# Earlier first-layernorm statistics in the attention loop, and a new hand-off of weighed expert rows from Vector to Scalar before the scatter-add

A Trainium2 kernel in raw Bass, reviewed for correctness before it was run.

## The reference

~~~python
import numpy as np
import jax
import jax.numpy as jnp
def _softmax(x, axis=-1):
    return jax.nn.softmax(x, axis=axis)
def _gelu(x):
    return jax.nn.gelu(x, approximate=True)
def _silu(x):
    return jax.nn.silu(x)
def _sigmoid(x):
    return jax.nn.sigmoid(x)
def _layernorm(x, axis=-1, eps=1e-05):
    m = jnp.mean(x, axis=axis, keepdims=True)
    v = jnp.var(x, axis=axis, keepdims=True)
    return (x - m) / jnp.sqrt(v + eps)
def _scatter_add(tgt, idx, src, axis=0):
    return tgt.at[idx].add(src)
def _segment_sum(src, seg, n):
    return jax.ops.segment_sum(src, seg, n)
kernel_name = 'mk_seq_preln_d1_jaxref_r4_775e1c'
def setup_inputs(seed: int=0):
    np.random.seed(seed)
    _w = jnp.asarray
    def _L0_attn_setup():
        import jax, jax.numpy as jnp
        import numpy as np
        MAX_W, MIN_W = (120, 24)
        key = jax.random.key(seed)
        ks = jax.random.split(key, 11)
        B, S, D, H = (2, 512, 256, 16)
        hd = D // H
        s = 1.0 / float(np.sqrt(D))
        return {'x': jax.random.normal(ks[0], (B, S, D), jnp.float32), 'alpha': jnp.float32(0.1), 'Wq': jax.random.normal(ks[1], (D, D), jnp.float32) * s, 'bq': jnp.zeros((D,), jnp.float32), 'Wk': jax.random.normal(ks[2], (D, D), jnp.float32) * s, 'bk': jnp.zeros((D,), jnp.float32), 'Wv': jax.random.normal(ks[3], (D, D), jnp.float32) * s, 'bv': jnp.zeros((D,), jnp.float32), 'W_o': jax.random.normal(ks[4], (H, hd, hd), jnp.float32), 'Wfc': jax.random.normal(ks[5], (D, D), jnp.float32) * s, 'bfc': jnp.zeros((D,), jnp.float32)}
    _L0_attn_in = _L0_attn_setup()
    def _L0_ffn_setup():
        import jax, jax.numpy as jnp
        import numpy as np
        DIM = 256
        HID = 512
        OUT = 256
        NE = 8
        TOPK = 2
        def _xavier(key, shape):
            fan_in, fan_out = (shape[-2], shape[-1])
            lim = jnp.sqrt(6.0 / (fan_in + fan_out))
            return jax.random.uniform(key, shape, jnp.float32, -lim, lim)
        key = jax.random.key(seed)
        ks = jax.random.split(key, 8)
        X = jax.random.normal(ks[0], (4, 256, DIM), jnp.float32)
        W1 = _xavier(ks[1], (NE, DIM, HID))
        W3 = _xavier(ks[2], (NE, DIM, HID))
        W2 = _xavier(ks[3], (NE, HID, OUT))
        b1 = jnp.zeros((NE, HID), jnp.float32)
        b3 = jnp.zeros((NE, HID), jnp.float32)
        b2 = jnp.zeros((NE, OUT), jnp.float32)
        Wg = _xavier(ks[4], (DIM, NE))
        bg = jnp.zeros((NE,), jnp.float32)
        Wf = _xavier(ks[5], (OUT, OUT))
        bf = jnp.zeros((OUT,), jnp.float32)
        return {'X': X, 'W1': W1, 'b1': b1, 'W3': W3, 'b3': b3, 'W2': W2, 'b2': b2, 'Wg': Wg, 'bg': bg, 'Wf': Wf, 'bf': bf}
    _L0_ffn_in = _L0_ffn_setup()
    _d = {'L0_attn_x': _L0_attn_in['x'], 'L0_attn_alpha': _L0_attn_in['alpha'], 'L0_attn_Wq': _L0_attn_in['Wq'], 'L0_attn_bq': _L0_attn_in['bq'], 'L0_attn_Wk': _L0_attn_in['Wk'], 'L0_attn_bk': _L0_attn_in['bk'], 'L0_attn_Wv': _L0_attn_in['Wv'], 'L0_attn_bv': _L0_attn_in['bv'], 'L0_attn_W_o': _L0_attn_in['W_o'], 'L0_attn_Wfc': _L0_attn_in['Wfc'], 'L0_attn_bfc': _L0_attn_in['bfc'], 'L0_ffn_W1': _L0_ffn_in['W1'], 'L0_ffn_b1': _L0_ffn_in['b1'], 'L0_ffn_W3': _L0_ffn_in['W3'], 'L0_ffn_b3': _L0_ffn_in['b3'], 'L0_ffn_W2': _L0_ffn_in['W2'], 'L0_ffn_b2': _L0_ffn_in['b2'], 'L0_ffn_Wg': _L0_ffn_in['Wg'], 'L0_ffn_bg': _L0_ffn_in['bg'], 'L0_ffn_Wf': _L0_ffn_in['Wf'], 'L0_ffn_bf': _L0_ffn_in['bf']}
    _x0 = _d['L0_attn_x']
    _d['L0_attn_x'] = jax.random.normal(jax.random.fold_in(jax.random.key(seed), 1), (16, 512, 256), dtype=_x0.dtype)
    del _x0
    return _d
def reference(L0_attn_x, L0_attn_alpha, L0_attn_Wq, L0_attn_bq, L0_attn_Wk, L0_attn_bk, L0_attn_Wv, L0_attn_bv, L0_attn_W_o, L0_attn_Wfc, L0_attn_bfc, L0_ffn_W1, L0_ffn_b1, L0_ffn_W3, L0_ffn_b3, L0_ffn_W2, L0_ffn_b2, L0_ffn_Wg, L0_ffn_bg, L0_ffn_Wf, L0_ffn_bf):
    def _L0_attn_ref(x, alpha, Wq, bq, Wk, bk, Wv, bv, W_o, Wfc, bfc):
        import jax, jax.numpy as jnp
        import numpy as np
        MAX_W, MIN_W = (120, 24)
        B, S, D = x.shape
        H, hd, _ = W_o.shape
        fluct = jnp.abs(x[:, -1] - x[:, -2])
        a = jax.nn.sigmoid(alpha)
        ewma_prev = fluct[0, 0]
        signal = a * fluct.mean() + (1.0 - a) * ewma_prev
        scale = jax.nn.sigmoid(signal)
        w = jnp.floor(MIN_W + (MAX_W - MIN_W) * scale).astype(jnp.int32)
        half = w // 2
        q = (x @ Wq + bq).reshape(B, S, H, hd).transpose(0, 2, 1, 3)
        k = (x @ Wk + bk).reshape(B, S, H, hd).transpose(0, 2, 1, 3)
        v = (x @ Wv + bv).reshape(B, S, H, hd).transpose(0, 2, 1, 3)
        inv_sqrt = 1.0 / float(np.sqrt(hd))
        scores = jnp.einsum('bhqd,bhkd->bhqk', q, k) * inv_sqrt
        idx = jnp.arange(S)
        band = jnp.abs(idx[:, None] - idx[None, :]) <= half
        scores = jnp.where(band[None, None], scores, -1e+30)
        attn = jax.nn.softmax(scores, axis=-1)
        out = jnp.einsum('bhqk,bhkd->bhqd', attn, v)
        out = jnp.einsum('bhqd,hdk->bhqk', out, W_o)
        out = out.transpose(0, 2, 1, 3).reshape(B, S, D)
        return out @ Wfc + bfc
    def _L0_ffn_ref(X, W1, b1, W3, b3, W2, b2, Wg, bg, Wf, bf):
        import jax, jax.numpy as jnp
        import numpy as np
        DIM = 256
        HID = 512
        OUT = 256
        NE = 8
        TOPK = 2
        def _xavier(key, shape):
            fan_in, fan_out = (shape[-2], shape[-1])
            lim = jnp.sqrt(6.0 / (fan_in + fan_out))
            return jax.random.uniform(key, shape, jnp.float32, -lim, lim)
        gating = jax.nn.softmax(X @ Wg + bg, axis=-1)
        top_k_indices = jnp.argsort(gating, axis=-1)[..., -TOPK:]
        h1 = jnp.einsum('bsd,edh->bseh', X, W1) + b1
        h3 = jnp.einsum('bsd,edh->bseh', X, W3) + b3
        h = jax.nn.silu(h1 * h3)
        expert_outputs = jnp.einsum('bseh,eho->bseo', h, W2) + b2
        topk_out = jnp.take_along_axis(expert_outputs, top_k_indices[..., None], axis=2)
        topk_w = jnp.take_along_axis(gating, top_k_indices, axis=-1)
        mixed = jnp.sum(topk_w[..., None] * topk_out, axis=2)
        return mixed @ Wf + bf
    x = L0_attn_x
    x = x + _L0_attn_ref(_layernorm(x, axis=-1), L0_attn_alpha, L0_attn_Wq, L0_attn_bq, L0_attn_Wk, L0_attn_bk, L0_attn_Wv, L0_attn_bv, L0_attn_W_o, L0_attn_Wfc, L0_attn_bfc)
    x = x + _L0_ffn_ref(_layernorm(x, axis=-1), L0_ffn_W1, L0_ffn_b1, L0_ffn_W3, L0_ffn_b3, L0_ffn_W2, L0_ffn_b2, L0_ffn_Wg, L0_ffn_bg, L0_ffn_Wf, L0_ffn_bf)
    return x
_drawn_inputs = setup_inputs
def setup_inputs(seed=0):
    import zlib
    import numpy as np
    out = dict(_drawn_inputs(seed))
    spreads = {'L0_attn_bq': (0.0, 0.1),
     'L0_attn_bk': (0.0, 0.8),
     'L0_attn_bv': (0.0, 0.1),
     'L0_attn_bfc': (0.0, 0.1),
     'L0_ffn_b1': (0.0, 0.339),
     'L0_ffn_b3': (0.0, 0.34),
     'L0_ffn_b2': (0.0, 0.1),
     'L0_ffn_bg': (0.0, 0.313),
     'L0_ffn_bf': (0.0, 0.1)}
    factors = {}
    for name, (base, spread) in spreads.items():
        noise = np.random.default_rng([zlib.crc32(name.encode()), seed]).standard_normal(out[name].shape)
        drawn = base * np.exp(spread * noise) if base else spread * noise
        out[name] = jnp.asarray(drawn.astype(out[name].dtype))
    for name, factor in factors.items():
        out[name] = (out[name] * factor).astype(out[name].dtype)
    return out
~~~

## The kernel before

This version passed the check below.

Parts that the change does not touch are left out, as marked.

~~~python
import numpy as np
import concourse.bass as bass
from concourse import mybir
from contextlib import ExitStack
F32 = mybir.dt.float32
F16 = mybir.dt.float16
BF16 = mybir.dt.bfloat16
I32 = mybir.dt.int32
U32 = mybir.dt.uint32
U16 = mybir.dt.uint16
ALU = mybir.AluOpType
ACT = mybir.ActivationFunctionType
AX = mybir.AxisListType
P = 128
B, S, D, H, HD = 16, 512, 256, 16, 16
MAX_W, MIN_W = 120, 24
HALF_MAX = MAX_W // 2
NT = S // P
NC = D // P
PAIRS = H // 2
Q = 64
NK = S // Q
ROUNDS = 2 * NK
WIN = Q + 2 * HALF_MAX
MAX_LEAD = 3
VALUE_LAG = 2
HELD = 6
EPS = 1e-5
NE, HID, TOPK = 8, 512, 2
FT = 256
NB = FT // P
MIN_TILES = 2
FILL = MIN_TILES * FT
FILL_ROWS = 512
FILLS = FILL // FILL_ROWS
KC = HID // P
TOKENS = B * S
REGION = TOKENS + FILL
META = 2 + 2 * 8
M_TOKEN, M_GATES = 0, 2
USED = META
ROW = 2 * D + META
NOWHERE = 1 << 20
NEG = -1e30
BOUND = 1.01 * float(np.sqrt(D * P))
W_TINY = 2.0 ** -30
X_SCALE = 2.0 ** 10
W_TOP = 2.0 ** 14
QK_TOP = 2.0 ** 11
M_SCALE = 2.0 ** 14
M_WQ, M_WK, M_WV, M_BQ, M_BK = range(5)
M_EB = 5
N_MAG = M_EB + 2 * NE
MAG_COLS = 32
EARLY = 4
LATE_ROUNDS = (4, 5, 7, 10, 11, 13, 14, 15)
N_MATS, MAT = 3, NC * HID
# ... lines 58 to 63 left out
def wait(eng, sem, value):
    if value <= 0:
        return
    eng.wait_ge(sem, value)
def after(eng, sem, value):
    if isinstance(value, int) and value <= 0:
        return
    eng.wait_ge(sem, value)
LEAD_BATCHES = 2
FIRST_STEP, LAST_STEP = -1, B + 1
PROMPT = B - 3
V_AT, T_AT, D_AT, QK_AT, G_AT, M_AT = (0, 1), (2, 3), (4, 5), (6, 7, 8, 9), (10, 11), (6, 13)
RANK_AT, LOGITS_AT, TURN_AT = 12, 14, 15
STAGES = (("V", 1, V_AT), ("M", 1, M_AT), ("T", 3, T_AT), ("QK", 3, QK_AT), ("D", -1, D_AT), ("G", -1, G_AT + (LOGITS_AT, TURN_AT)),
          ("R", -2, (RANK_AT,)))
GW = 32
NORM_ROUND, HIGH_ROUND = 9, 11
LOAD_ROUNDS, SQUARE_ROUNDS, SCALE_ROUNDS = (12, 13, 14), (2, 4, 5), (1, 4, 5)
def shared_bank_jobs():
    order = []
    for b in range(LEAD_BATCHES):
        order.extend(("T", b, c) for c in range(NC))
        order.extend(("QK", b, k) for k in range(4))
    for i in range(FIRST_STEP, LAST_STEP + 1):
        for n in range(ROUNDS):
            for stage, ahead, rounds in STAGES:
                if exists(i + ahead):
                    order.extend((stage, i + ahead, k) for k, at in enumerate(rounds) if at == n)
    return {job: n for n, job in enumerate(order)}
JOBS = shared_bank_jobs()
def job(stage, b, k):
    n = JOBS[(stage, b, k)]
# ... lines 96 to 118 left out
T_COUNT, T_FIRST, T_FILL, T_LAST = range(4)
def fill(nc, sp, io, kept, e, s_fill):
    at = sp.value_load(kept["table"][0:1, T_FILL, e:e + 1], min_val=e * REGION, max_val=e * REGION + TOKENS)
    for part in range(FILLS):
        sp.dma_start(io["routed"][bass.ds(at + part * FILL_ROWS, FILL_ROWS), :].rearrange("(p b) r -> p b r", p=P), kept["fill_rows"][:]).then_inc(s_fill, 16)
def build_setup(nc, io, keep):
    with ExitStack() as ctx:
        def sb(name, shape, dt=F32):
            return ctx.enter_context(nc.sbuf_tensor(name, shape, dt))
        def sem(name):
            return ctx.enter_context(nc.semaphore(name))
# ... lines 130 to 156 left out
        p_w2f = ctx.enter_context(nc.psum_tensor("p_w2f", [P, 2, KC, D], F32))
        p_set = ctx.enter_context(nc.psum_tensor("p_set", [P, 4, 512], F32))
        T_BANK, ALL_BANK, WC_BANK, BIAS_BANK = range(4)
# ... lines 160 to 169 left out
        LD, AL, REST = 7, 4, 7
        @block.sync
        def _(sp):
# ... lines 173 to 190 left out
            sp.dma_start(bv_cols[:], io["bv"]).then_inc(s_rest, 16)
            for n, dst in (("bfc", bfc_row), ("bf", keep["bf_half"])):
                sp.dma_start(dst[:], io[n].rearrange("(a n) -> a n", a=1).to_broadcast([P, D])).then_inc(s_rest, 16)
            sp.dma_start(keep["bg_row"][:], io["bg"].rearrange("(a n) -> a n", a=1).to_broadcast([P, 8])).then_inc(s_rest, 16)
# ... lines 195 to 227 left out
        def _(act):
# ... lines 229 to 240 left out
            for e in range(EARLY):
                act.wait_ge(s_wf, e + 1)
                if e >= 2:
                    act.wait_ge(s_w2f[e % 2], 16 * (e // 2))
                nc.scalar.activation(w2f[e % 2][:], p_w2f[:, e % 2], ACT.Copy).then_inc(s_wfc, 1)
                act.wait_ge(s_wfc, e + 1)
                act.dma_start(io["w2f"][e], w2f[e % 2][:].rearrange("p c d -> p (c d)")).then_inc(s_w2f[e % 2], 16)
# ... lines 248 to 407 left out
def build_attention(nc, io, keep):
    with ExitStack() as ctx:
        def sb(name, shape, dt=F32):
            return ctx.enter_context(nc.sbuf_tensor(name, shape, dt))
        def pb(name, shape, dt=F32):
            return ctx.enter_context(nc.psum_tensor(name, shape, dt))
        def sem(name):
            return ctx.enter_context(nc.semaphore(name))
# ... lines 416 to 466 left out
        mag_dram = nc.dram_tensor("mag_dram", [NE, P, N_MATS], F32, kind="Internal").ap()
        qk_dram = nc.dram_tensor("qk_dram", [2, 2, NC, 2, 3, Q, S], F16, kind="Internal").ap()
# ... lines 469 to 485 left out
        STACK_DMAS, STAGE_DMAS = 4, 6
        MROW_DMAS = 4
        HALF = PAIRS // 2
        STEPS = range(FIRST_STEP, LAST_STEP + 1)
        LATE = NE - EARLY
# ... lines 491 to 493 left out
        def _(sp):
# ... lines 495 to 543 left out
            for i in STEPS:
# ... lines 545 to 554 left out
                if exists(i + 2) and i > FIRST_STEP:
                    for w in range(2):
                        stack(i + 2, 0, w)
                if stored_expert(i) is not None:
                    store_high_weights(stored_expert(i))
                if exists(i + 1):
                    store_max(i + 1, 0)
                if exists(i + 3):
                    stage(i + 3, 0)
                if stored_expert(i) is not None:
                    store_low_weights(stored_expert(i))
                if exists(i + 1):
# ... lines 567 to 569 left out
                if i == B - 1:
                    sp.wait_ge(s_wst, 16 * (2 * N_MATS + 1) * NE)
                    for part in range(2):
                        sp.dma_start(keep["w_first"][part][:], io["w_split"][0, part].rearrange("p (k c) -> p k c", k=N_MATS)).then_inc(s_mags, 16)
                    sp.dma_start(mags[:], io["w_mags"].rearrange("e p k -> p e k")).then_inc(s_mags, 16)
            sp.wait_ge(s_tab, 1)
# ... lines 576 to 579 left out
        def _(pool):
            def rstd(var, rs):
                return nc.gpsimd.tensor_tensor(rs[:], var[:], keep["neg_half"][:], ALU.pow)
            def norm(b):
                pool.wait_ge(s_mv1, b + 1)
                wait(pool, s_xn, b)
# ... lines 586 to 591 left out
            def note(b):
                words = rows[b % 3][:, :, 2 * D:ROW]
                pool.wait_ge(s_ch, b + 1)
                nc.gpsimd.tensor_copy(words[:, :, M_TOKEN:M_TOKEN + 2].bitcast(I32)[:, :, 0], keep["token"][:])
                nc.gpsimd.tensor_copy(words[:, :, M_GATES:META].bitcast(F32), gates[:]).then_inc(s_noted, 1)
                pool.drain()
                nc.gpsimd.tensor_scalar(keep["token"][:], keep["token"][:], float(S), 0.0, ALU.add, ALU.add)
# ... lines 599 to 619 left out
            for b in range(LEAD_BATCHES):
                if b:
                    norm(b)
                for k in range(4):
                    split_qk(b, k)
            norm(2)
            for i in STEPS:
                if exists(i - 1):
                    pool.wait_ge(s_att, 2 * i)
                if exists(i - 2):
                    low_rows(i - 2)
# ... lines 631 to 634 left out
                if exists(i + 3):
                    split_qk(i + 3, 0)
                if exists(i - 1):
                    second_norm(i - 1)
                if stored_expert(i) is not None:
                    low_weights(stored_expert(i), 0)
                if exists(i + 3):
                    split_qk(i + 3, 1)
                    split_qk(i + 3, 2)
                if stored_expert(i) is not None:
                    low_weights(stored_expert(i), 1)
                if exists(i + 3):
                    split_qk(i + 3, 3)
                if stored_expert(i) is not None:
                    low_weights(stored_expert(i), 2)
                if exists(i - 3) and i - 3 < PROMPT:
                    scatter(i - 3, 1)
                if exists(i):
                    pool.wait_ge(s_att, 2 * i + 1)
                if exists(i + 4):
                    norm(i + 4)
                if exists(i - 2) and i - 2 >= PROMPT:
                    for j in range(TOPK):
                        scatter(i - 2, j)
                if split_expert(i) is not None:
                    all_magnitudes(split_expert(i))
            for p in range(3):
                pool.wait_ge(s_scat[p], 16 * TOPK * NT * len(range(p, B, 3)))
        @block.scalar
        def _(act):
            def norm(b):
                act.wait_ge(s_rs1, b + 1)
                filled(act, s_full, "T", b - 1, 1)
                for t in range(NT):
                    last = nc.scalar.activation(xn[:, t, :], xt[b % HELD][:, t, :], ACT.Identity, bias=shift1[:, t:t + 1], scale=rs1[:, t:t + 1])
                last.then_inc(s_xn, 1)
# ... lines 671 to 677 left out
            def transposed_hi(b, c):
# ... lines 679 to 681 left out
                act.wait_ge(s_full[bank], full)
                nc.scalar.activation(xh[b % 2][:, c, :], p_sh[:, bank, :], ACT.Copy).then_inc(s_xh, 1)
            def scaled_qk(b, k):
                bank, _, full = job("QK", b, k)
# ... lines 686 to 692 left out
            def scaled_values(b, k):
# ... lines 694 to 697 left out
                nc.scalar.activation(v[b % 3][:, 4 * k:4 * k + 4, :, 0:HD].rearrange("p j u d -> p (j u) d"),
                                     p_sh[:, bank, :].rearrange("p (n d) -> p n d", d=HD), ACT.Copy, scale=unscale[:, 2:3]).then_inc(s_free[bank], 1)
            def exps(b, n):
                r = ROUNDS * b + n
# ... lines 702 to 707 left out
            def maxima(b, gk):
                bank, _, full = job("M", b, gk)
                act.wait_ge(s_full[bank], full)
                wait(act, s_mrow[gk], 16 * MROW_DMAS * b)
                nc.scalar.activation(m_rows[:, gk, :], p_sh[0:Q // 2, bank, 0:P], ACT.Copy, scale=-1.0 / M_SCALE).then_inc(s_free[bank], 1)
            def gate_operand(b, c):
                bank, _, full = job("G", b, c)
                act.wait_ge(s_full[bank], full)
                nc.scalar.activation(xt2[:, c, :], p_sh[:, bank, :], ACT.Copy).then_inc(s_free[bank], 1)
            def logit_rows(b):
                bank, _, full = job("G", b, 2)
                act.wait_ge(s_full[bank], full)
                nc.scalar.activation(lg_rows[:], p_sh[:, bank, 0:P], ACT.Copy).then_inc(s_free[bank], 1)
            def high_rows(b):
                act.wait_ge(s_x2n, b + 1)
                wait(act, s_scat[b % 3], 128 * (b // 3))
                nc.scalar.activation(rows[b % 3][:, :, 0:D], x2n[:], ACT.Copy).then_inc(s_hi2, 1)
            def load_late_weights():
                for n in range(LATE):
                    act.dma_start(w2_t[n], io["W2"][EARLY + n].rearrange("(c p) h -> p c h", p=P)).then_inc(s_w2, 16)
            def keep_late(h):
                act.wait_ge(s_wfp, h + 1)
                wait(act, s_w2f[h % 2], 16 * (h // 2))
                nc.scalar.activation(out_t[:, h % 2, :], p_out[:, h % 2, :], ACT.Copy).then_inc(s_wfc, 1)
                act.wait_ge(s_wfc, h + 1)
                act.dma_start(io["w2f"][EARLY + h // 2, :, S * (h % 2):S * (h % 2) + S], out_t[:, h % 2, :]).then_inc(s_w2f[h % 2], 16)
# ... lines 734 to 757 left out
            def scaled_weights(e, k):
                act.drain()
                if k == 0:
                    act.wait_ge(s_winv, e + 1)
                nc.scalar.activation(w_mat[:, k, :], w_mat[:, k, :], ACT.Copy, scale=w_inv[:, k:k + 1])
                act.drain()
                nc.scalar.activation(w_hi[:, k, :], w_mat[:, k, :], ACT.Copy).then_inc(s_whi, 1)
            def gate_exp(b):
                act.wait_ge(s_lg, b + 1)
                nc.scalar.activation(ge[:], lg[:], ACT.Exp).then_inc(s_ge, 1)
            load_late_weights()
            for b in range(LEAD_BATCHES):
                if b:
                    norm(b)
                for c in range(NC):
                    transposed_hi(b, c)
                for k in range(4):
                    scaled_qk(b, k)
            for i in STEPS:
                for n in range(ROUNDS):
                    if exists(i):
                        exps(i, n)
                    if stored_expert(i) is not None and n == SCALE_ROUNDS[0]:
                        scaled_weights(stored_expert(i), 0)
                    if exists(i - 1) and n == NORM_ROUND:
# ... lines 783 to 816 left out
        def _(dve):
# ... lines 818 to 830 left out
            def first_stats(b):
# ... lines 832 to 837 left out
                nc.vector.tensor_scalar(var1[:], mv1[:, :, 1], EPS, X_SCALE ** -2, ALU.add, ALU.mult).then_inc(s_mv1, 1)
            def norm_part_stats(b, tiles):
                dve.wait_ge(s_x[b % HELD], 16 * NT * (b // HELD + 1))
                part_stats(xt[b % HELD], st1, tiles)
# ... lines 842 to 858 left out
            def row_max(r):
                b, gk, k = r // ROUNDS, r % ROUNDS // NK, r % NK
                lo, hi, _ = window(k)
                if k == 0:
                    filled(dve, s_full, "M", b - 2, gk)
                dve.wait_ge(s_sc, r + 1)
                maxes = mx[:, b % 2, gk, 0:Q // 2].rearrange("p (e s k) -> p e s k", e=2, k=NK)[:, :, :, k]
                nc.vector.tensor_reduce(out=maxes, in_=max_buffer(r, p_max, p_exp)[:, :, 0:2 * WIN].rearrange("p e (s w) -> p e s w", s=2)[:, :, :, 0:hi - lo],
# ... lines 867 to 883 left out
            def turn_back(b, gk):
                dve.drain()
                nc.vector.transpose(att[:, gk, :], att_t).then_inc(s_att, 1)
            def residual(b, k):
                if k == 0:
# ... lines 889 to 989 left out
            for b in range(LEAD_BATCHES):
                if b:
                    norm_part_stats(b, range(NT))
                    first_stats(b)
                for c in range(NC):
                    transposed_lo(b, c)
            norm_part_stats(2, range(NT))
            first_stats(2)
            for r in range(MAX_LEAD):
                row_max(r)
            for i in STEPS:
                for n in range(ROUNDS):
                    r = max_round(i, n)
                    if r is not None:
                        row_max(r)
                    if exists(i - 1) and n == 3:
                        turn_back(i - 1, 1)
                    if exists(i + 3):
                        if n - 1 in T_AT:
                            transposed_lo(i + 3, T_AT.index(n - 1))
                    if exists(i - 2):
                        if n == 0:
# ... lines 1012 to 1016 left out
                    if exists(i - 1):
# ... lines 1018 to 1021 left out
                        if n - 1 in D_AT:
                            residual(i - 1, D_AT.index(n - 1))
                        if n == D_AT[1] + 1:
                            dve.drain()
# ... lines 1026 to 1029 left out
                            second_stats(i - 1)
                    if exists(i):
                        if n == 9:
                            take_out(i, 0)
                        if n == 10:
                            divide(i, 0)
                        if n == 11:
                            turn_back(i, 0)
                    if exists(i - 2) and n == RANK_AT + 1:
                        place(i - 2)
                    if split_expert(i) is not None and n == 12:
                        magnitudes(split_expert(i))
                    if stored_expert(i) is not None and n == 0:
                        weight_scales(stored_expert(i))
                    if exists(i + 4):
                        if n in (11, 12):
                            norm_part_stats(i + 4, range(2 * (n - 11), 2 * (n - 11) + 2))
                        if n == 14:
                            first_stats(i + 4)
            expert_tables()
            expert_scales()
            dve.drain()
        @block.tensor
        def _(pe):
            def shared(stage, b, k):
                bank, free, _ = job(stage, b, k)
                wait(pe, s_free[bank], free)
                return bank
            def transposes(stage, b, c, src, ready):
                bank = shared(stage, b, c)
                if c == 0:
                    pe.wait_ge(ready, b + 1)
                for t in range(NT):
# ... lines 1063 to 1105 left out
            def score_for_max(r):
# ... lines 1107 to 1109 left out
                wait(pe, s_mx, r - 1 if r <= ROUNDS else r)
                masked_scores(max_buffer(r, p_max, p_exp), n, qs[b % 2], ks[b % 2], 3 * HD).then_inc(s_sc, 1)
            def score_for_exp(b, n):
                if n % NK == 0:
# ... lines 1114 to 1140 left out
            def output(b, k):
# ... lines 1142 to 1144 left out
                if k == 0:
                    pe.wait_ge(s_att, 2 * b + 2)
                for t in (2 * k, 2 * k + 1):
                    for a in range(NC):
# ... lines 1149 to 1192 left out
            for i in STEPS:
                for n in range(ROUNDS):
                    r = max_round(i, n)
                    if r is not None:
                        score_for_max(r)
                    if exists(i):
                        score_for_exp(i, n)
                    r = value_round(i, n)
                    if r is not None:
                        weigh_values(r)
                    if exists(i + 1):
                        if n in V_AT:
                            values(i + 1, V_AT.index(n))
                        if n in M_AT:
                            transpose_max(i + 1, M_AT.index(n))
                    if exists(i + 3):
                        if n in T_AT:
                            transposes("T", i + 3, T_AT.index(n), xn, s_xn)
                        if n in QK_AT:
                            project(i + 3, QK_AT.index(n))
                    if exists(i - 1):
                        if n in D_AT:
                            output(i - 1, D_AT.index(n))
                        if n in G_AT:
                            transposes("G", i - 1, G_AT.index(n), x2n, s_x2n)
                        if n == LOGITS_AT:
                            gate_logits(i - 1)
# ... lines 1220 to 1223 left out
                    if i == FIRST_STEP and n in LATE_ROUNDS:
                        late_product(LATE_ROUNDS.index(n))
def build_kept(nc, ctx):
    def sb(name, shape, dt=F32):
        return ctx.enter_context(nc.sbuf_tensor(name, shape, dt))
    keep = {"ident": sb("ident", [P, P]), "ident_h": sb("ident_h", [P, P], F16), "bf_half": sb("bf_half", [P, D]),
            "runs": sb("runs", [P, NE]), "expert_row": sb("expert_row", [P, NE])}
    return keep
def build_attention_kept(nc, ctx, keep):
    def sb(name, shape, dt=F32):
        return ctx.enter_context(nc.sbuf_tensor(name, shape, dt))
# ... lines 1235 to 1261 left out
    keep["s_x"] = [ctx.enter_context(nc.semaphore(f"s_x{p}")) for p in range(HELD)]
    for name in ("s_mv1", "s_rs1", "s_xn"):
        keep[name] = ctx.enter_context(nc.semaphore(name))
def build_experts(nc, io, kept):
    with ExitStack() as ctx:
        def sb(name, shape, dt=F32):
            return ctx.enter_context(nc.sbuf_tensor(name, shape, dt))
        def pb(name, shape, dt=F32):
            return ctx.enter_context(nc.psum_tensor(name, shape, dt))
        def sem(name):
            return ctx.enter_context(nc.semaphore(name))
        w = [kept["w_first"]] + [[sb(f"w_{n}{e}", [P, N_MATS, MAT], F16) for n in ("hi", "lo")] for e in range(1, NE)]
        columns, opener = sb("columns", [P, 2, NC, FT], U16), sb("opener", [1, 2], U16)
        words = sb("words", [P, NB, USED], U16)
        tokens, tick = sb("tokens", [P, NB, 2], U16), sb("tick", [P, NB + 1])
        xt = sb("xt_parts", [P, 2, NC, FT], F16)
        t1 = [sb(f"t1_{m}", [P, FT]) for m in range(KC)]
        t3 = [sb(f"t3_{q}", [P, 2, FT]) for q in range(2)]
        hf = [sb(f"hf_{q}", [P, 2, FT]) for q in range(2)]
        h = [sb(f"h_{n}", [P, KC, FT], F16) for n in ("hi", "lo")]
        y = sb("y", [P, NB, D])
        yw = sb("yw", [P, NB, D])
        p_h = pb("p_h", [P, KC, 2, FT])
        p_y = pb("p_y", [P, NB, D])
        s_w = [sem(f"s_w{e}") for e in range(NE)]
        s_fill, s_rows, s_words, s_tc = sem("s_fill"), sem("s_rows"), sem("s_words"), sem("s_tc")
        s_h, s_t1, s_p, s_silu, s_lo = (sem(n) for n in ("s_h13", "s_t1", "s_prod", "s_silu", "s_hlo"))
        s_r, s_y, s_yw, s_tick = sem("s_result"), sem("s_y"), sem("s_yw"), sem("s_tick")
        s_tok = sem("s_tok")
        s_sc = [sem(f"s_ysc{b}") for b in range(NB)]
        block = ctx.enter_context(nc.Block())
        MAX_TILES = TOKENS // FT
        assert KC == 4
        XT_PARTS = 1
        def load_count(eng, e):
            return eng.value_load(kept["table"][0:1, T_COUNT, e:e + 1], min_val=MIN_TILES, max_val=MAX_TILES)
        def load_first(eng, e):
            return eng.value_load(kept["table"][0:1, T_FIRST, e:e + 1], min_val=MIN_TILES * e, max_val=MAX_TILES * e)
        def load_last(eng, e):
            return eng.value_load(kept["table"][0:1, T_LAST, e:e + 1], min_val=MIN_TILES * (e + 1) - 1, max_val=MAX_TILES * (e + 1) - 1)
        def tiles(eng, body):
            for e in range(NE):
                body(e, load_last(eng, e - 1) if e else None, e - 1)
                count, first = load_count(eng, e), load_first(eng, e)
# ... lines 1306 to 1309 left out
        def _(sp):
            def weights(e):
                for part in range(2):
                    sp.dma_start(w[e][part][:], io["w_split"][e, part].rearrange("p (k c) -> p k c", k=N_MATS)).then_inc(s_w[e], 16)
            def load(at, g):
                after(sp, s_tc, g)
                sp.dma_start(opener[:], io["routed"][bass.ds(at, 1), 0:2]).then_inc(s_rows, 16)
                sp.dma_start_transpose(columns[:].rearrange("p a c f -> p (a c) f"), io["routed"][bass.ds(at, FT), 0:2 * D]).then_inc(s_rows, 16)
            for e in range(NE):
# ... lines 1319 to 1321 left out
                if e + 1 < NE:
                    fill(nc, sp, io, kept, e + 1, s_fill)
                    weights(e + 1)
                count, first = load_count(sp, e), load_first(sp, e)
                with sp.Fori(0, count - 1) as j:
                    load(e * REGION + FT + j * FT, first + j + 1)
            last_tile = load_last(sp, NE - 1)
            load(0, last_tile + 1)
        @block.tensor
        def _(pe):
            def hidden(e, p, m):
                if m == 0:
                    pe.wait_ge(s_tc, XT_PARTS if p is None else XT_PARTS * p + 2 * XT_PARTS)
                if m % 2 == 0 and p is not None:
                    pe.wait_ge(s_p, KC * p + m + 2)
                for k in range(2):
# ... lines 1338 to 1342 left out
            def result(e, g, m):
                if m == 0:
                    after(pe, s_y, g)
                if m % 2 == 0:
                    pe.wait_ge(s_lo, 2 * g + m // 2 + 1)
                for b in range(NB):
                    for n, (a, v) in enumerate(((0, 0), (0, 1), (1, 0))):
                        last = nc.tensor.matmul(p_y[:, b, :], h[a][:, m, P * b:P * b + P], w[e][v][:, 2, D * m:D * m + D],
                                                start=(m == 0 and n == 0 and b % 2 == 0), stop=(m == KC - 1 and n == 2),
                                                skip_group_check=True)
                if m % 2:
                    last.then_inc(s_r, 1)
            def body(e, p, before):
                if e and before != e:
                    pe.wait_ge(s_w[e], 32)
                hidden(e, p, 0)
                hidden(e, p, 1)
                if p is not None:
                    result(before, p, 0)
                hidden(e, p, 2)
                hidden(e, p, 3)
                if p is not None:
                    for m in range(1, KC):
                        result(before, p, m)
            last_tile = tiles(pe, body)
            for m in range(KC):
                result(NE - 1, last_tile, m)
        @block.scalar
        def _(act):
            def first_factor(e, g, m):
                act.wait_ge(s_h, KC * g + m + 1)
                nc.scalar.activation(t1[m][:], p_h[:, m % KC, 0, :], ACT.Identity, bias=kept["b13"][:, 0, e, m:m + 1],
                                     scale=kept["undo"][:, e:e + 1]).then_inc(s_t1, 1)
            def silu(g, q):
                act.wait_ge(s_p, KC * g + 2 * q + 2)
                nc.scalar.activation(hf[q][:], t3[q][:], ACT.Silu).then_inc(s_silu, 1)
            def load_words(at, g):
                after(act, s_tok, NB * g)
                after(act, s_yw, NB * g)
                act.dma_start(words[:], io["routed"][bass.ds(at, FT), 2 * D:2 * D + USED].rearrange("(b p) r -> p b r", p=P)).then_inc(s_words, 16)
            def take_tokens(g):
                act.wait_ge(s_words, 16 * g + 16)
                for b in range(NB):
                    after(act, s_sc[b], 16 * g)
                    nc.scalar.activation(tokens[:, b, :], words[:, b, M_TOKEN:M_TOKEN + 2], ACT.Copy).then_inc(s_tok, 1)
            def body(e, p, before, at):
                g = 0 if p is None else p + 1
                first_factor(e, g, 0)
                first_factor(e, g, 1)
                if p is not None:
                    load_words(at, p)
                silu(g, 0)
                first_factor(e, g, 2)
                first_factor(e, g, 3)
                silu(g, 1)
                if p is not None:
                    take_tokens(p)
            at = None
            for e in range(NE):
                body(e, load_last(act, e - 1) if e else None, e - 1, at)
                count, first = load_count(act, e), load_first(act, e)
                with act.Fori(0, count - 1) as j:
                    body(e, first + j, e, e * REGION + j * FT)
                at = e * REGION + count * FT - FT
            last_tile = load_last(act, NE - 1)
            load_words(at, last_tile)
            take_tokens(last_tile)
        @block.vector
        def _(dve):
            def copy_columns(g):
                dve.wait_ge(s_rows, 32 * g + 32)
                after(dve, s_h, KC * g)
                nc.vector.tensor_copy(xt[:], columns[:].bitcast(F16)).then_inc(s_tc, 1)
            def product(e, g, m):
                dve.wait_ge(s_t1, KC * g + m + 1)
                nc.vector.scalar_tensor_tensor(t3[m // 2][:, m % 2, :], p_h[:, m % KC, 1, :], kept["b13"][:, 1, e, m:m + 1], t1[m][:],
                                               ALU.add, ALU.mult).then_inc(s_p, 1)
            def split(e, g, p, q):
                dve.wait_ge(s_silu, 2 * g + q + 1)
                if p is not None:
                    dve.wait_ge(s_r, 2 * p + q + 1)
                nc.vector.tensor_scalar(h[0][:, 2 * q:2 * q + 2, :], hf[q][:], kept["h_scale"][:, e:e + 1], None, ALU.mult)
                dve.drain()
                nc.vector.scalar_tensor_tensor(h[1][:, 2 * q:2 * q + 2, :], hf[q][:], kept["h_scale"][:, e:e + 1], h[0][:, 2 * q:2 * q + 2, :],
                                               ALU.mult, ALU.subtract).then_inc(s_lo, 1)
            def take_result(e, g):
                dve.wait_ge(s_r, 2 * g + 2)
                after(dve, s_yw, NB * g)
                nc.vector.scalar_tensor_tensor(y[:], p_y[:], kept["undo2"][:, e:e + 1],
                                               kept["b2_rows"][:, e, None, :].to_broadcast([P, NB, D]), ALU.mult, ALU.add).then_inc(s_y, 1)
            def weigh(e, g):
                dve.drain()
                dve.wait_ge(s_words, 16 * g + 16)
                for b in range(NB):
                    after(dve, s_sc[b], 16 * g)
                    nc.vector.scalar_tensor_tensor(yw[:, b, :], y[:, b, :], words[:, b, M_GATES + 2 * e:M_GATES + 2 * e + 2].bitcast(F32),
                                                   kept["bf_half"][:], ALU.mult, ALU.add).then_inc(s_yw, 1)
            def body(e, p, before):
                g = 0 if p is None else p + 1
                product(e, g, 0)
                product(e, g, 1)
                product(e, g, 2)
                copy_columns(g + 1)
                product(e, g, 3)
                split(e, g, p, 0)
                if p is not None:
                    take_result(before, p)
                split(e, g, p, 1)
                if p is not None:
                    weigh(before, p)
            copy_columns(0)
            last_tile = tiles(dve, body)
            take_result(NE - 1, last_tile)
            weigh(NE - 1, last_tile)
        @block.gpsimd
        def _(pool):
            def body(p, head):
                g = 0 if p is None else p + 1
                if head:
                    for b in range(NB):
                        after(pool, s_sc[b], 16 * g)
                for b in range(NB):
                    if p is not None:
                        pool.wait_ge(s_tick, NB * p + b + 1)
                    pool.wait_ge(s_tok, NB * g + b + 1)
                    pool.wait_ge(s_yw, NB * g + b + 1)
                    nc.gpsimd.tensor_tensor(tick[:, b:b + 1], tick[:, NB:NB + 1], tick[:, NB:NB + 1], ALU.add).then_inc(s_tick, 1)
                    nc.gpsimd.indirect_dma_start(out=io["out"].rearrange("b s d -> (b s) d"), out_offset=bass.IndirectOffsetOnAxis(
                        ap=tokens[:, b, :].bitcast(I32), axis=0), in_=yw[:, b, :], in_offset=None,
                        bounds_check=TOKENS - 1, oob_is_err=False, compute_op=ALU.add).then_inc(s_sc[b], 16)
            nc.gpsimd.memset(tick[:], 0.0)
            pool.drain()
            for e in range(NE):
                body(load_last(pool, e - 1) if e else None, True)
                count, first = load_count(pool, e), load_first(pool, e)
                with pool.Fori(0, count - 1) as j:
                    body(first + j, False)
            last_tile = load_last(pool, NE - 1)
            for b in range(NB):
                pool.wait_ge(s_sc[b], 16 * last_tile + 16)
def build_routing_kept(nc, ctx, keep):
    def sb(name, shape, dt=F32):
        return ctx.enter_context(nc.sbuf_tensor(name, shape, dt))
# ... lines 1486 to 1496 left out
def build_program(nc, io):
    io = dict(io)
    io["routed"] = nc.dram_tensor("routed", [NE * REGION, ROW], U16, kind="Internal").ap()
    io["w2f"] = nc.dram_tensor("w2f_scratch", [NE, P, MAT], F32, kind="Internal").ap()
    io["w_split"] = nc.dram_tensor("w_split", [NE, 2, P, N_MATS * MAT], F16, kind="Internal").ap()
    io["w_mags"] = nc.dram_tensor("w_mags", [NE, P, N_MATS], F32, kind="Internal").ap()
    with ExitStack() as ctx:
        kept = build_kept(nc, ctx)
        build_routing_kept(nc, ctx, kept)
        with ExitStack() as inner:
            build_attention_kept(nc, inner, kept)
            build_setup(nc, io, kept)
            build_attention(nc, io, kept)
        build_experts(nc, io, kept)
_INS = {"x": "L0_attn_x", "alpha": "L0_attn_alpha", "Wq": "L0_attn_Wq", "bq": "L0_attn_bq", "Wk": "L0_attn_Wk", "bk": "L0_attn_bk",
        "Wv": "L0_attn_Wv", "bv": "L0_attn_bv", "W_o": "L0_attn_W_o", "Wfc": "L0_attn_Wfc", "bfc": "L0_attn_bfc",
        "W1": "L0_ffn_W1", "b1": "L0_ffn_b1", "W3": "L0_ffn_W3", "b3": "L0_ffn_b3", "W2": "L0_ffn_W2", "b2": "L0_ffn_b2",
        "Wg": "L0_ffn_Wg", "bg": "L0_ffn_bg", "Wf": "L0_ffn_Wf", "bf": "L0_ffn_bf"}
def kernel(**inputs):
# ... lines 1516 to 1521 left out
    for name, given in _INS.items():
# ... lines 1523 to 1553 left out
        io[name] = nc.dram_tensor(f"in_{name}", a.shape, _mybir.dt.from_np(a.dtype), kind="ExternalInput").ap()
    io["out"] = nc.dram_tensor("out_0", [B, S, D], _mybir.dt.float32, kind="ExternalOutput").ap()
# ... lines 1556 to 1559 left out
~~~

## The change

In the attention phase, the statistics of batch i+4 move to rounds 8 and 12. The GpSimd `norm(i + 4)` then runs ahead of the second scatter and no longer needs its pacing wait on `s_att`. In the expert phase, the Vector engine applies the gate in place in `y` right after `take_result`, so it no longer stalls on the scatter semaphore. The Scalar engine copies tokens and rows into the scatter buffers, and one semaphore, `s_yw`, covers both.

~~~diff
--- before.py
+++ after.py
@@ -76,9 +76,9 @@
 RANK_AT, LOGITS_AT, TURN_AT = 12, 14, 15
 STAGES = (("V", 1, V_AT), ("M", 1, M_AT), ("T", 3, T_AT), ("QK", 3, QK_AT), ("D", -1, D_AT), ("G", -1, G_AT + (LOGITS_AT, TURN_AT)),
           ("R", -2, (RANK_AT,)))
 GW = 32
-NORM_ROUND, HIGH_ROUND = 9, 11
+NORM_ROUND, HIGH_ROUND, STATS_ROUNDS = 9, 11, (8, 12)
 LOAD_ROUNDS, SQUARE_ROUNDS, SCALE_ROUNDS = (12, 13, 14), (2, 4, 5), (1, 4, 5)
 def shared_bank_jobs():
     order = []
     for b in range(LEAD_BATCHES):
@@ -646,14 +646,12 @@
                 if exists(i + 3):
                     split_qk(i + 3, 3)
                 if stored_expert(i) is not None:
                     low_weights(stored_expert(i), 2)
+                if exists(i + 4):
+                    norm(i + 4)
                 if exists(i - 3) and i - 3 < PROMPT:
                     scatter(i - 3, 1)
-                if exists(i):
-                    pool.wait_ge(s_att, 2 * i + 1)
-                if exists(i + 4):
-                    norm(i + 4)
                 if exists(i - 2) and i - 2 >= PROMPT:
                     for j in range(TOPK):
                         scatter(i - 2, j)
                 if split_expert(i) is not None:
@@ -1041,11 +1039,12 @@
                         magnitudes(split_expert(i))
                     if stored_expert(i) is not None and n == 0:
                         weight_scales(stored_expert(i))
                     if exists(i + 4):
-                        if n in (11, 12):
-                            norm_part_stats(i + 4, range(2 * (n - 11), 2 * (n - 11) + 2))
-                        if n == 14:
+                        if n in STATS_ROUNDS:
+                            part = STATS_ROUNDS.index(n)
+                            norm_part_stats(i + 4, range(2 * part, 2 * part + 2))
+                        if n == STATS_ROUNDS[1]:
                             first_stats(i + 4)
             expert_tables()
             expert_scales()
             dve.drain()
@@ -1286,9 +1285,9 @@
         s_w = [sem(f"s_w{e}") for e in range(NE)]
         s_fill, s_rows, s_words, s_tc = sem("s_fill"), sem("s_rows"), sem("s_words"), sem("s_tc")
         s_h, s_t1, s_p, s_silu, s_lo = (sem(n) for n in ("s_h13", "s_t1", "s_prod", "s_silu", "s_hlo"))
         s_r, s_y, s_yw, s_tick = sem("s_result"), sem("s_y"), sem("s_yw"), sem("s_tick")
-        s_tok = sem("s_tok")
+        s_yg = sem("s_y_weighed")
         s_sc = [sem(f"s_ysc{b}") for b in range(NB)]
         block = ctx.enter_context(nc.Block())
         MAX_TILES = TOKENS // FT
         assert KC == 4
@@ -1376,16 +1375,17 @@
             def silu(g, q):
                 act.wait_ge(s_p, KC * g + 2 * q + 2)
                 nc.scalar.activation(hf[q][:], t3[q][:], ACT.Silu).then_inc(s_silu, 1)
             def load_words(at, g):
-                after(act, s_tok, NB * g)
                 after(act, s_yw, NB * g)
                 act.dma_start(words[:], io["routed"][bass.ds(at, FT), 2 * D:2 * D + USED].rearrange("(b p) r -> p b r", p=P)).then_inc(s_words, 16)
-            def take_tokens(g):
+            def send(g):
                 act.wait_ge(s_words, 16 * g + 16)
                 for b in range(NB):
+                    act.wait_ge(s_yg, NB * g + b + 1)
                     after(act, s_sc[b], 16 * g)
-                    nc.scalar.activation(tokens[:, b, :], words[:, b, M_TOKEN:M_TOKEN + 2], ACT.Copy).then_inc(s_tok, 1)
+                    nc.scalar.activation(tokens[:, b, :], words[:, b, M_TOKEN:M_TOKEN + 2], ACT.Copy)
+                    nc.scalar.activation(yw[:, b, :], y[:, b, :], ACT.Copy).then_inc(s_yw, 1)
             def body(e, p, before, at):
                 g = 0 if p is None else p + 1
                 first_factor(e, g, 0)
                 first_factor(e, g, 1)
@@ -1395,9 +1395,9 @@
                 first_factor(e, g, 2)
                 first_factor(e, g, 3)
                 silu(g, 1)
                 if p is not None:
-                    take_tokens(p)
+                    send(p)
             at = None
             for e in range(NE):
                 body(e, load_last(act, e - 1) if e else None, e - 1, at)
                 count, first = load_count(act, e), load_first(act, e)
@@ -1405,9 +1405,9 @@
                     body(e, first + j, e, e * REGION + j * FT)
                 at = e * REGION + count * FT - FT
             last_tile = load_last(act, NE - 1)
             load_words(at, last_tile)
-            take_tokens(last_tile)
+            send(last_tile)
         @block.vector
         def _(dve):
             def copy_columns(g):
                 dve.wait_ge(s_rows, 32 * g + 32)
@@ -1433,11 +1433,10 @@
             def weigh(e, g):
                 dve.drain()
                 dve.wait_ge(s_words, 16 * g + 16)
                 for b in range(NB):
-                    after(dve, s_sc[b], 16 * g)
-                    nc.vector.scalar_tensor_tensor(yw[:, b, :], y[:, b, :], words[:, b, M_GATES + 2 * e:M_GATES + 2 * e + 2].bitcast(F32),
-                                                   kept["bf_half"][:], ALU.mult, ALU.add).then_inc(s_yw, 1)
+                    nc.vector.scalar_tensor_tensor(y[:, b, :], y[:, b, :], words[:, b, M_GATES + 2 * e:M_GATES + 2 * e + 2].bitcast(F32),
+                                                   kept["bf_half"][:], ALU.mult, ALU.add).then_inc(s_yg, 1)
             def body(e, p, before):
                 g = 0 if p is None else p + 1
                 product(e, g, 0)
                 product(e, g, 1)
@@ -1446,11 +1445,10 @@
                 product(e, g, 3)
                 split(e, g, p, 0)
                 if p is not None:
                     take_result(before, p)
+                    weigh(before, p)
                 split(e, g, p, 1)
-                if p is not None:
-                    weigh(before, p)
             copy_columns(0)
             last_tile = tiles(dve, body)
             take_result(NE - 1, last_tile)
             weigh(NE - 1, last_tile)
@@ -1463,9 +1461,8 @@
                         after(pool, s_sc[b], 16 * g)
                 for b in range(NB):
                     if p is not None:
                         pool.wait_ge(s_tick, NB * p + b + 1)
-                    pool.wait_ge(s_tok, NB * g + b + 1)
                     pool.wait_ge(s_yw, NB * g + b + 1)
                     nc.gpsimd.tensor_tensor(tick[:, b:b + 1], tick[:, NB:NB + 1], tick[:, NB:NB + 1], ALU.add).then_inc(s_tick, 1)
                     nc.gpsimd.indirect_dma_start(out=io["out"].rearrange("b s d -> (b s) d"), out_offset=bass.IndirectOffsetOnAxis(
                         ap=tokens[:, b, :].bitcast(I32), axis=0), in_=yw[:, b, :], in_offset=None,
~~~

## The check

The check is the build for the chip, then a run in the instruction-level simulator with its race detector on. The run must end, and the outputs must be finite and agree with the reference within bounds. The ways it can end:

A. it passes
B. a data race: two accesses to the same memory (SBUF, PSUM or DRAM) that nothing orders, a PSUM bank conflict among them
C. a semaphore race: a wait that different increments can meet, or an increment or clear that is not ordered with a wait and can change what the wait sees
D. deadlock or hang: instructions wait on each other for ever, whether the build finds the cycle, the simulator stops, or the run times out
E. NaN or inf turns up in an output or on the way
F. wrong values: finite, but they differ from the reference by more than the check allows
G. a read of memory that was never written or still holds another tile's data, or an access out of bounds
H. the build refuses the kernel: no space, an operand or instruction that the hardware rules do not allow, or a check of the builder such as low-precision accumulation
I. the chip stops the program with an error

## The review, before the run

**Expert phase, buffer by buffer (NB = 2)**

`y`:
- `take_result(g)` writes it after `after(dve, s_yw, NB * g)`. `s_yw` now comes from the Scalar copy that reads `y`, so both reads of tile g-1 have ended.
- `weigh` opens with `dve.drain()`, which covers the read after write on the same engine. It then works in place on disjoint halves.
- Scalar reads half b only after `act.wait_ge(s_yg, NB * g + b + 1)`.

`yw` and `tokens`:
- Both are written after `after(act, s_sc[b], 16 * g)`, so scatter (g-1, b) has landed.
- GpSimd waits for `s_yw >= NB*g + b + 1`. The tokens copy has no increment of its own, but it sits just before the `yw` copy on the same engine. The Trainium skill (PSUM page) calls the Scalar queue strict FIFO. The passing version relies on the same thing in `norm`, where only `last.then_inc(s_xn, 1)` covers four activations.

`words`:
- The load for tile g waits for `s_yw >= 2g`.
- That needs both `yw` copies of tile g-1. Each follows the token read of its half and the wait on `s_yg`, which ends the Vector gate reads. Dropping `s_tok` loses no edge.

**Counts**
- `s_yg` and `s_yw` each rise by 2 per tile and have one incrementing engine.
- `s_sc[b]` has one scatter in flight: scatter (g, b) needs `s_yw`, which needs `s_sc[b] >= 16g`.
- `s_words` has one load in flight.
- The tail calls on `last_tile` match on Scalar, Vector and GpSimd.

**Cycles**
- Scalar order is factors 0 and 1, `load_words(p)`, silu 0, factors 2 and 3, silu 1, `send(p)`.
- Vector order is products, split 0, `take_result(p)`, `weigh(p)`, split 1.
- `weigh(p)` needs `load_words(p)` and PE results of tile p, whose halves were split in the previous body. It does not need silu 1 or `send(p)`.
- Split 1 needs silu 1, which precedes `send(p)`.
- `send(p)` needs `weigh(p)` and the scatter of p-1, which GpSimd can issue after `send(p-1)`. There is no loop.
- `hf[q]` is safe: silu(g, q) waits on products that follow both splits of g-1 on Vector.

**Attention phase**

*Statistics.*
- `STATS_ROUNDS.index(n)` gives tiles 0–1 at round 8 and 2–3 at round 12, so all four are covered.
- `first_stats` directly after `norm_part_stats` already occurs in the lead-in, so its own drain must suffice.
- Overwriting `mv1` and `var1` at round 12 follows `transposed_lo(i+3)` at rounds 3 and 4. That depends on `xn` of i+3, hence on GpSimd having finished `norm(i+3)`.

*Removed wait `s_att >= 2*i + 1`.*
- `turn_back(i, 0)` runs at round 11 on Vector and `first_stats(i+4)` at round 12. The `s_mv1` wait in `norm` therefore implies the removed one.
- For late steps without a norm, the old wait at round 11 could not have guarded `place` at round 13 or `magnitudes` at round 12. Those consumers must have their own waits.

*Scatter (i-3, 1) now behind `norm(i + 4)`.*
- It now starts after round 12 of step i.
- `place(i-2)` is at round 13, after `first_stats`, so even a wait there on the scatter cannot close a cycle. With `first_stats` still at round 14 it could have.
- `high_rows(i-1)` waits only for batch i-4, scattered in step i-1.

*Input slot.* x(i+4) takes the slot of x(i-2) (HELD = 6). By the visible schedule that batch's residual ran in step i-1, so round 8 should find the load free to proceed.

**Numerics.** The gate multiply and `bf_half` add are the same; an fp32 Copy follows. Shapes and dtypes are unchanged, and the semaphore count is equal.

**Least trusted place.** The sync-queue code that loads x(i+4) is not shown. If an earlier entry of that queue waited on something later than round 8 of step i, Vector would now block three rounds earlier than before and could stall the ring. The visible order, with the load apparently ahead of `stack(i + 2, …)`, argues against this.

Chances: A 87%, B 4%, C 2%, D 4%, E 0.5%, F 1%, G 0.5%, H 1%, I 0%.

Forecast: A

## The result

The version passed the check. It also gave the right result on a Trainium2 chip.

## Which parts matter

Each of these was run through the same check:

- the change without its part at lines 650 to 1047 (from `if exists(i - 3) and i - 3 < PROMPT:`) of the kernel before: passed the check

## Why

**Row buffer `y`.** The Vector engine now fills `y`, weighs it in place, and leaves it for Scalar to copy out.
- `take_result` for tile g waits with `after(dve, s_yw, NB * g)`. The increments of `s_yw` now sit on the Scalar copy `nc.scalar.activation(yw[:, b, :], y[:, b, :], ACT.Copy)`. For tile 3 the wait asks for 6, which is both copies of tiles 0, 1 and 2.
- `dve.drain()` at the head of `weigh` stands between the write of `y` and its in-place update.
- `act.wait_ge(s_yg, NB * g + b + 1)` keeps Scalar off half b until it is weighed.
- A small slip would be to make `take_result` wait on `s_yg`. Vector raises that semaphore itself, so after the last body `take_result(NE - 1, last_tile)` could overwrite `y` while Scalar was still held on `s_sc[b]` in the `send` before it (not run). Inside the bodies, the products ahead of `take_result` wait for `s_t1`, which Scalar raises after that `send`.

**Scatter operands `yw` and `tokens`.**
- Both are written after `after(act, s_sc[b], 16 * g)`, so the previous scatter of that half has landed.
- For these two buffers GpSimd now waits only for `s_yw`. The token copy has no increment, but it stands directly before the `yw` copy on the same in-order engine. With the two copies swapped, `s_yw` would no longer cover the tokens (not run).

**Words.** `load_words` lost its `s_tok` wait and kept `after(act, s_yw, NB * g)`. Each `s_yw` increment follows that half's token read on Scalar and, through `s_yg`, its gate read on Vector. Both readers are covered.

**No cycle between Vector and Scalar.**
- Vector order is products, split 0, `take_result(p)`, `weigh(p)`, split 1.
- Scalar order is two factors, `load_words(p)`, silu 0, two factors, silu 1, `send(p)`.
- `take_result(p)` and `load_words(p)` wait for `send(p-1)`, which ends the previous Scalar body.
- `weigh(p)` waits for `load_words(p)`, which comes early in the same Scalar body. Split 1 waits for silu 1, which stands before `send(p)`.
- `send(p)` waits for `weigh(p)` and for the scatter of p-1.
- Every wait points to something whose own needs lie earlier. A load of the words placed after silu 1 would still fit, because silu 1 needs only the products. A `send(p)` placed before silu 1 would also wait only on earlier work.

**Attention schedule.**
- Rounds 8 and 12 map to tiles 0–1 and 2–3, and `first_stats(i + 4)` follows at round 12.
- Vector issues `turn_back(i, 0)` at round 11, before that. While batch i+4 exists, the `s_mv1` wait in `norm` therefore covers the removed `s_att >= 2*i + 1`.
- On GpSimd, `norm(i + 4)` now precedes `scatter(i - 3, 1)`. On Vector, `first_stats` at round 12 precedes `place(i - 2)` at round 13. Had `first_stats` stayed at round 14, a wait in `place` on that scatter would have closed a cycle (not run; the body of `place` is not printed).

**What the runs decide.** The full change passed. It also passed with the attention part at lines 650 to 1047 taken out, so the expert hand-off holds on either schedule. The attention part alone was not run.

**Not settled.** For i from 12 to 15 no `norm` replaces the removed wait. That nothing there needed it rests on the pass and on function bodies that are not printed. The same holds for the load of x(i+4) arriving in time for round 8. The trip counts of the expert loops come from the routing, so other inputs would exercise other counts.

## On a chip

The Trainium skill (VectorE: DVE Perf Modes) reports stale same-engine reads after a write on silicon when nothing separates the two instructions. Here the code puts `dve.drain()` between `take_result` and `weigh`, and the run on a Trainium2 chip gave the right result. That run shows one execution, not every timing.

## The review in hindsight

The forecast was right. The deciding step was following `s_yw` to its new place on the Scalar copy: "both reads of tile g-1 have ended", together with the note that the unsignalled token copy sits just before the signalled `yw` copy.

There is one real gap. The list under "Cycles" leaves out that `take_result(p)` used to wait on Vector's own increments and now waits on Scalar's `send(p-1)`, which itself waits on scatter p-2. The edge is harmless because `send(p-1)` ends the previous Scalar body, but it is a new cross-engine wait and belonged in the list.

The removed `s_att` wait was closed well while batch i+4 exists, since round 11 precedes round 12 on Vector. For the later steps the review inferred that the consumers "must have their own waits". The pass agrees with that.

## What to carry to other kernels

When a semaphore's increment moves to another engine, list every wait on it again: each one now means something else, and a wait that was trivially met may have become a cross-engine edge. When a semaphore is dropped, find for each old waiter an increment that comes after the same access: for a compute access, on a later compute instruction of the same in-order engine, or else behind another wait that covers the access. When a pacing wait is removed, name the later wait that implies it, and check the trips where that later wait is skipped.
